# A change to a kernel

A Trainium2 kernel in Tile. Each change is traced through the code before it is run; then its result is given, and at the end why.

## The inputs

The reference program's inputs, by name, type and shape:

~~~text
x: float32 [1250, 512]
src: int32 [40000]
dst: int32 [40000]
L0_gnn_W_self: float32 [512, 512]
L0_gnn_W_neigh: float32 [512, 512]
L0_gnn_b: float32 [512]
L0_ffn_Wr_sp: float32 [512, 8]
L0_ffn_br_sp: float32 [8]
L0_ffn_Wr_fq: float32 [512, 8]
L0_ffn_br_fq: float32 [8]
L0_ffn_Ws1: float32 [512, 256]
L0_ffn_bs1: float32 [256]
L0_ffn_Ws2: float32 [256, 512]
L0_ffn_bs2: float32 [512]
L0_ffn_W1_sp: float32 [8, 512, 256]
L0_ffn_b1_sp: float32 [8, 256]
L0_ffn_W2_sp: float32 [8, 256, 512]
L0_ffn_b2_sp: float32 [8, 512]
L0_ffn_W1_fq: float32 [8, 512, 256]
L0_ffn_b1_fq: float32 [8, 256]
L0_ffn_W2_fq: float32 [8, 256, 512]
L0_ffn_b2_fq: float32 [8, 512]
L1_gnn_Wk: float32 [512, 256]
L1_gnn_bk: float32 [256]
L1_gnn_Wq: float32 [512, 256]
L1_gnn_bq: float32 [256]
L1_gnn_Wv: float32 [512, 256]
L1_gnn_bv: float32 [256]
L1_gnn_Wa: float32 [256, 512]
L1_gnn_ba: float32 [512]
L1_gnn_Wf: float32 [512, 512]
L1_gnn_bf: float32 [512]
L1_ffn_W_gate: float32 [512, 8]
L1_ffn_b_gate: float32 [8]
L1_ffn_W_thr: float32 [512, 1]
L1_ffn_b_thr: float32 [1]
L1_ffn_W_exp: float32 [8, 512, 512]
L1_ffn_b_exp: float32 [8, 512]
~~~

## The kernel

This version passes the check below. Parts that the changes do not touch are left out, as marked.

~~~python
from contextlib import ExitStack
import concourse.bass as bass
import concourse.tile as tile
from concourse import mybir
from concourse.bass import ds
from concourse.masks import make_identity
from concourse._compat import with_exitstack
FP = mybir.dt.float32
FR = mybir.dt.float32r
HP = mybir.dt.float16
I32 = mybir.dt.int32
U16 = mybir.dt.uint16
AF = mybir.ActivationFunctionType
OP = mybir.AluOpType
# ... lines 15 to 20 left out
E = 8
# ... lines 22 to 24 left out
TP = 125
NT = N // TP
KD = D // 128
S = 2 * NT
OV = 2 * E
NB = OV + 16 + 2 * E
SE = E - 2
# ... lines 32 to 38 left out
GC = GE // TP
EC = NE // TP
CW = 14
# ... lines 42 to 47 left out
def kernel_body(ctx: ExitStack, tc: tile.TileContext, a: dict, out: bass.AP):
    nc = tc.nc
    PS = bass.MemoryType.PSUM
    const = ctx.enter_context(tc.tile_pool(name="const", bufs=1))
    persist = ctx.enter_context(tc.tile_pool(name="persist", bufs=1))
    dram = ctx.enter_context(tc.tile_pool(name="dram", bufs=1, space=bass.MemoryType.DRAM))
    stage = ctx.enter_context(tc.tile_pool(name="stage", bufs=2))
# ... lines 55 to 60 left out
    def split(hi, lo, src, engine=nc.vector):
        nc.scalar.copy(hi, src)
        return engine.tensor_tensor(lo, src, hi.bitcast(FP), OP.subtract)
    def fill(s, *parts):
        at, shapes = 0, []
        for m in parts:
            k, c = m.shape[0] // 128, m.shape[1]
# ... lines 68 to 74 left out
    def halves(fetched, pool, which=None, first=0, by_pool=False):
        s, shapes = fetched
        r = []
        for q, (at, k, c) in enumerate(shapes):
            if which in (None, q):
                hi, lo = (pool.tile([128, k, c], FR, name=f"{n}{first + q}", tag=f"{n}{first + q}") for n in ("wh", "wl"))
                split(hi, lo, s[:, at:at + k * c].rearrange("p (k c) -> p k c", k=k), nc.gpsimd if by_pool else nc.vector)
# ... lines 82 to 97 left out
    Ysd = dram.tile([SE * XB * 128, D], FP, name="Ysd")
# ... lines 99 to 115 left out
    O = const.tile([TP, NT + 1, 2 * E], HP, name="O")
    nc.gpsimd.memset(O[:, NT, :], 0.0)
# ... lines 118 to 126 left out
    def scales(mv, i=None):
# ... lines 128 to 130 left out
        nc.vector.scalar_tensor_tensor(shift, mv[:, 0:1], -1.0, rstd, op0=OP.mult, op1=OP.mult)
# ... lines 132 to 134 left out
    def normed(i, scales, by_vector=False, pool=None):
        xn = (pool or xnp).tile([TP, D], FP, name="xn")
        if by_vector:
            nc.vector.tensor_scalar(xn, x[:, i, :], scales[0], scales[1], op0=OP.mult, op1=OP.add)
# ... lines 139 to 176 left out
    def routed(i, xt, psum):
# ... lines 178 to 186 left out
        nc.vector.tensor_scalar(lgt[:, q], dif[:, q], 0.0, -float(E), op0=OP.is_equal, op1=OP.mult)
        nc.vector.tensor_tensor(lgt[:, q], lgt[:, q], e_i[:, None, :].to_broadcast(w), OP.add)
        nc.vector.tensor_reduce(gate[:, q], lgt[:, q], AX.X, OP.min)
        nc.vector.tensor_tensor(O[:, i].rearrange("p (s e) -> p s e", s=2), lgt[:, q],
                                gate[:, q, None].to_broadcast(w), OP.is_equal)
# ... lines 192 to 205 left out
    cj = gp.tile([TP, NT * CW, GC], HP, name="cj")
    nc.vector.tensor_copy(cj, ci[:, :, None].to_broadcast([TP, NT * CW, GC]))
    C = gp.tile([126, NT, NC], FR, name="C")
    Js = [gp.tile([TP, NT, W, GC], HP, name=f"J{q}") for q in range(4)]
# ... lines 210 to 218 left out
    with gctx as ph:
        pss = ph.enter_context(tc.tile_pool(name="pss", bufs=4, space=PS))
# ... lines 221 to 254 left out
        nc.vector.tensor_scalar(hi, ids_i[:, 0, :], 1.0 / TP, -0.496, op0=OP.mult, op1=OP.add)
        nc.vector.tensor_scalar(hi, hi, MAGIC, MAGIC, op0=OP.add, op1=OP.subtract)
        lo = pre.tile([NG, GE], FP, name="lo")
        nc.vector.scalar_tensor_tensor(lo, hi, -float(TP), ids_i[:, 0, :], op0=OP.mult, op1=OP.add)
        nc.vector.scalar_tensor_tensor(dl, hi, float(CW), dl, op0=OP.mult, op1=OP.add)
        cells = gp.tile([TP, 2, NG, GC], HP, name="cells")
        for q, t in enumerate((dl, lo)):
# ... lines 262 to 264 left out
            nc.scalar.copy(cells[:, q].rearrange("p g c -> p c g"), pj)
        pre_ctx.close()
        wp = ph.enter_context(tc.tile_pool(name="wp", bufs=2))
# ... lines 268 to 278 left out
        def steps():
            ws = []
            for f in fetched:
                hi, lo = (wp.tile([128, KD, D], FR, name=n, tag=n) for n in ("wh", "wl"))
                for k in range(KD):
                    part = f[0][:, k * D:(k + 1) * D]
                    nc.scalar.copy(hi[:, k, :], part)
# ... lines 286 to 290 left out
            for i in range(NT):
                lhs = ahead
                for q, w in enumerate(ws):
# ... lines 294 to 300 left out
                    else:
                        nc.scalar.copy(x[:, i, :], p[:TP])
# ... lines 303 to 308 left out
        def finish(j, pa, deg):
# ... lines 310 to 315 left out
            nc.vector.scalar_tensor_tensor(x[:, j, :], pa, rdeg, x[:, j, :], op0=OP.mult, op1=OP.add)
# ... lines 317 to 320 left out
        with tc.If(bad_v == 0) as cond:
            with ExitStack() as arm:
                with tc.tile_pool(name="oh", bufs=4) as oh, \
                        tc.tile_pool(name="psc", bufs=4, space=PS) as psc:
# ... lines 325 to 330 left out
                    def merge(g, pc, base):
                        win = C[:TP, :, ds(base, W)]
                        if g % 2 == 0:
                            nc.tensor.matmul(pc, identr[:TP, :TP], win, start=False, stop=True)
                            nc.scalar.copy(win, pc)
# ... lines 336 to 338 left out
                    for g in range(NG):
# ... lines 340 to 346 left out
                        shape = [TP, NT, CW, GC]
                        nc.vector.tensor_tensor(
                            J[:, :, :CW, :], cj.rearrange("p (i d) c -> p i d c", d=CW),
                            cells[:, 0, g, None, None, :].to_broadcast(shape), OP.is_equal)
                        L = oh.tile([TP, TP, GC], HP, name="L")
                        nc.vector.tensor_tensor(
                            L, cj[:, :TP], cells[:, 1, g, None, :].to_broadcast([TP, TP, GC]), OP.is_equal)
# ... lines 354 to 369 left out
                with tc.tile_pool(name="ctp", bufs=2) as ctp, tc.tile_pool(name="psct", bufs=4, space=PS) as psct:
# ... lines 371 to 398 left out
        with cond.Else():
            with ExitStack() as arm:
# ... lines 401 to 418 left out
                for j in range(NT):
                    pc = psc.tile([TP, 3, BANK], FP, name="spc")
                    for c in range(EC):
                        od = oh.tile([TP, TP], HP, name="od")
                        nc.vector.tensor_scalar(od, cols[:, tok(j)], ids[:, 1, c:c + 1], None, op0=OP.is_equal)
                        os_ = flats[c % 2][:, :N]
                        nc.vector.tensor_scalar(os_, cols[:, :N], ids[:, 0, c:c + 1], None, op0=OP.is_equal)
# ... lines 426 to 453 left out
    def stacked_rows(pool, rows, name):
        n = sum(r.shape[0] for r in rows)
        s = xnp.tile([n, D], FP, name="stk", tag="xn")
        at = 0
        for r in rows:
            nc.sync.dma_start(s[at:at + r.shape[0]], r)
            at += r.shape[0]
        t = pool.tile([96, D], FR, name=name)
        nc.vector.memset(t.bitcast(FP), 0.0)
        for q in (0, 64):
            nc.scalar.copy(t[q:q + n], s)
        nc.vector.tensor_tensor(t[32:32 + n], s, t[:n].bitcast(FP), OP.subtract)
        return t
    def stacked_gates(pool, G, n, psum, name):
        t = pool.tile([96, NP], FR, name=name)
        nc.gpsimd.memset(t.bitcast(FP), 0.0)
        for i0 in range(0, NT, 4):
            ni = min(4, NT - i0)
            pt = psum.tile([128, BANK], FP, name="ptg", tag="sm")
            for i in range(ni):
                nc.tensor.transpose(pt[:n, tok(i)], G[:, i0 + i, :], ident[:TP, :TP])
            src, c = pt[:n, :ni * TP], slice(i0 * TP, (i0 + ni) * TP)
            for q in range(2):
                nc.scalar.copy(t[32 * q:32 * q + n, c], src)
# ... lines 478 to 482 left out
    pss = psctx.enter_context(tc.tile_pool(name="bps", bufs=8, space=PS))
    with ExitStack() as ph:
# ... lines 485 to 518 left out
        def second_product(h, w2, dst):
            y = ep.tile([128, 2, D], FP, name="y", tag="y")
            for b in range(2):
# ... lines 522 to 525 left out
                nc.scalar.copy(y[:, b, :], p)
# ... lines 527 to 547 left out
        fp = fr.enter_context(tc.tile_pool(name="fp", bufs=1))
        with tc.high_priority():
# ... lines 550 to 558 left out
            ones, below = (room[:, 256 + 64 * q:256 + 64 * (q + 1)].bitcast(HP)[:, :TP] for q in range(2))
# ... lines 560 to 568 left out
            node = room[:, 680:680 + S // 2].bitcast(HP)
            nc.vector.tensor_copy(node, node_i)
            unit0 = shared_in(0)
            ws1, = halves(f_sh, ep, 0, by_pool=True)
# ... lines 573 to 578 left out
        colsS = fp.tile([TP, 128, S], HP, name="colsS")
        for q in range(4):
            c = slice(q * 32, (q + 1) * 32)
            nc.scalar.copy(colsS[:, c], cols_i[:, c, None].to_broadcast([TP, 32, S]))
        with tc.high_priority():
            O8 = O[:, :NT].rearrange("p i (s e) -> p (i s) e", s=2)
            pr = pss.tile([TP, NT + 1, 2 * E], FP, name="prk", tag="sm")
            nc.tensor.matmul(pr, below, O, start=True, stop=False)
            for i in range(NT):
                nc.tensor.matmul(pr[:, i + 1:], ones, O[:, i:i + 1, :].to_broadcast([TP, NT - i, 2 * E]),
# ... lines 589 to 591 left out
            nc.vector.tensor_tensor(t8, O8, pr[:, :NT].rearrange("p i (s e) -> p (i s) e", s=2), OP.mult)
            nc.vector.tensor_reduce(rank, t8, AX.X, OP.add)
            blk = fp.tile([TP, S], FP, name="blk")
            nc.vector.tensor_scalar(blk, rank, 1.0 / 128, -0.498, op0=OP.mult, op1=OP.add)
            nc.vector.tensor_scalar(blk, blk, MAGIC, MAGIC, op0=OP.add, op1=OP.subtract)
            row = fp.tile([TP, S], HP, name="row")
            nc.vector.scalar_tensor_tensor(row, blk, -128.0, rank, op0=OP.mult, op1=OP.add)
            more = fp.tile([TP, 2 * E], FP, name="more")
            nc.vector.tensor_scalar(more, pr[:, NT], 1.0, 1.0 / 256, op0=OP.max, op1=OP.mult)
# ... lines 601 to 603 left out
            nc.vector.tensor_tensor(tm, tri, more[:, None, :].to_broadcast([TP, 2 * E, 2 * E]), OP.mult)
# ... lines 605 to 607 left out
            nc.vector.tensor_scalar(step[:, 0], cols[:, :2 * E], 2.0, None, op0=OP.mult)
            nc.vector.tensor_scalar(step[:, 0, E:], step[:, 0, E:], 16.0, None, op0=OP.add)
            nc.vector.tensor_tensor(step[:, 1], ends, more, OP.subtract)
            nc.vector.tensor_scalar(step[:, 1], step[:, 1], 2.0, OV - 2.0, op0=OP.mult, op1=OP.add)
            nc.vector.tensor_tensor(step[:, 1], step[:, 1], step[:, 0], OP.subtract)
            first = fp.tile([TP, 2, S], FP, name="first")
            for q in range(2):
                nc.vector.tensor_tensor(
                    t8.rearrange("p (i s) e -> p i (s e)", s=2), O[:, :NT],
                    step[:, q, None, :].to_broadcast([TP, NT, 2 * E]), OP.mult)
                nc.vector.tensor_reduce(first[:, q], t8, AX.X, OP.add)
            far = fp.tile([TP, S], FP, name="far")
            nc.vector.scalar_tensor_tensor(far, blk, 1.5, first[:, 1], op0=OP.is_gt, op1=OP.mult)
            nc.vector.tensor_tensor(blk, blk, first[:, 0], OP.add)
            blkh = fp.tile([TP, S], HP, name="blkh")
            nc.vector.tensor_tensor(blkh, blk, far, OP.add)
            R = fp.tile([TP, 128, S], HP, name="R")
            nc.vector.tensor_tensor(R, colsS, row[:, None, :].to_broadcast([TP, 128, S]), OP.is_equal)
            B = fp.tile([TP, NB, S], HP, name="B")
            nc.vector.tensor_tensor(B, colsS[:, :NB], blkh[:, None, :].to_broadcast([TP, NB, S]), OP.is_equal)
            nc.vector.tensor_tensor(B, B, node[:, None, :].to_broadcast([TP, NB, S]), OP.mult)
# ... lines 629 to 634 left out
        with tc.high_priority(2000):
            pli = pss.tile([128, NB], FP, name="pli", tag="sm")
            for s in range(S):
                nc.tensor.matmul(pli, R[:, :, s], B[:, :, s], start=(s == 0), stop=(s == S - 1))
            nc.vector.tensor_copy(list_i, pli)
# ... lines 640 to 651 left out
        def biases():
            nc.vector.scalar_tensor_tensor(rank, blkh, 128.0, row, op0=OP.mult, op1=OP.add)
# ... lines 654 to 656 left out
            G = fp.tile([TP, NT, 2 * E + 1], FP, name="G")
            nc.vector.memset(G[:, :, 2 * E:], 1.0)
            nc.vector.tensor_tensor(t8, O8, gate[:, :, None].to_broadcast(wideS), OP.mult)
            nc.vector.tensor_copy(G[:, :, :2 * E], t8.rearrange("p (i s) e -> p i (s e)", s=2))
            return (stacked_gates(bp, G, 2 * E + 1, pss, "Gs"),
# ... lines 662 to 672 left out
        def weights(z):
            st = stages[z % 4]
            if order[z] is None:
                return of_any(nc.values_load(regs2[0:1, 1:2], engines=SPe, max_val=2 * E - 1, **why), st)
            return early[z] if z in early else fetch(st, a["W1_all"][order[z]], a["W2_all"][order[z]]), b1[:, order[z] + 1, :]
        def bring(z):
            return weights(z) + (rows_of(list_i[:, block(z):block(z) + 2]),)
        def gather(i):
# ... lines 681 to 684 left out
            nc.vector.scalar_tensor_tensor(x[:, i, :], yg, gate[:, c:c + 1], x[:, i, :], op0=OP.mult, op1=OP.add)
        got = [bring(z) for z in range(3)]
        def first(z):
            xs = turned(got[z][2])
            w1, = halves(got[z][0], ep, 0, by_pool=z == 0)
# ... lines 690 to 699 left out
        ws2, = halves(f_sh, bp, 1, by_pool=True)
# ... lines 701 to 704 left out
        for z in range(n):
# ... lines 706 to 722 left out
            if z == n - 1:
                wqk = halves(f_qk, wq, by_pool=True)
                wv, = halves(f_v, wq, first=2, by_pool=True)
# ... lines 726 to 748 left out
    with ExitStack() as fr:
        f2 = fr.enter_context(tc.tile_pool(name="df2", bufs=3, side="right"))
        fp = fr.enter_context(tc.tile_pool(name="dfp", bufs=1, side="right"))
# ... lines 752 to 762 left out
        def summed(i):
# ... lines 764 to 767 left out
            with tc.issue_after(last[0]) if last else ExitStack():
                nc.vector.scalar_tensor_tensor(x[:, i, :], yg, gate[:, c:c + 1], x[:, i, :], op0=OP.mult, op1=OP.add)
# ... lines 770 to 837 left out
    gc = gctx.enter_context(tc.tile_pool(name="gc", bufs=1, side="right"))
# ... lines 839 to 861 left out
    def score(s):
# ... lines 863 to 878 left out
        nc.vector.scalar_tensor_tensor(ex[:, :, :n], ex[:, :, :n], 3.0e38,
                                       CTs[t, j][:, None, :n].to_broadcast([TP, 2, n]), op0=OP.min, op1=OP.mult)
        return ex
    def weighed(t, pr, po):
# ... lines 883 to 887 left out
        for q in range(2):
# ... lines 889 to 891 left out
            if t < 2:
                nc.scalar.copy(den[m][r, :n], w)
# ... lines 894 to 896 left out
    def shares(t, m):
# ... lines 898 to 903 left out
        if t < 2:
# ... lines 905 to 911 left out
            nc.gpsimd.tensor_tensor(num[m], num[m], den[m], OP.mult)
        else:
            nc.vector.reciprocal(den[m][:, :n], den[m][:, :n])
            nc.vector.tensor_tensor(num[m][:, :n], num[m][:, :n], den[m][:, :n], OP.mult)
        nc.scalar.copy(oT[t][0][:, m, :n], num[m][:, :n])
# ... lines 917 to 949 left out
    def prepared_gates():
# ... lines 951 to 953 left out
        nc.sync.dma_start(s[:, :, E:], a["L1_ffn_W_thr"].rearrange("(k p) e -> p k e", p=128))
        g["w"] = [gc.tile([128, (KD - 1) * E1 + 128], FR, name=f"wg{q}") for q in range(2)]
        for t in g["w"]:
            nc.gpsimd.memset(t[:, KD * E1:].bitcast(FP), 0.0)
        s = s.rearrange("p k e -> p (k e)")
        nc.vector.tensor_copy(g["w"][0][:, :KD * E1], s)
        nc.gpsimd.tensor_tensor(g["w"][1][:, :KD * E1], s, g["w"][0][:, :KD * E1].bitcast(FP), OP.subtract)
        g["b"] = gc.tile([TP, E1], FP, name="bg")
        nc.sync.dma_start(g["b"][:, :E], a["L1_ffn_b_gate"][None, :].to_broadcast([TP, E]))
        nc.sync.dma_start(g["b"][:, E:], a["L1_ffn_b_thr"][None, :].to_broadcast([TP, 1]))
        ints = gc.tile([TP, 128], I32, name="gints")
        nc.gpsimd.iota(ints, pattern=[[1, 128]], base=0, channel_multiplier=0)
        g["cols"] = gc.tile([TP, 128], FP, name="gcols")
        nc.vector.tensor_copy(g["cols"], ints)
        g["colsh"] = gc.tile([TP, 128], HP, name="gcolsh")
        nc.vector.tensor_copy(g["colsh"], ints)
        g["cols1"] = gc.tile([TP, 128], HP, name="gcols1")
        nc.vector.tensor_scalar(g["cols1"], g["cols"], 1.0, None, op0=OP.add)
        nint = gc.tile([TP, NT], I32, name="nint")
        nc.gpsimd.iota(nint, pattern=[[TP, NT]], base=0, channel_multiplier=1)
        g["node"] = gc.tile([TP, NT], HP, name="gnode")
        nc.vector.tensor_copy(g["node"], nint)
        g["ones"], g["below"] = (gc.tile([TP, TP], HP, name=f"g{n}") for n in ("ones", "below"))
        nc.gpsimd.memset(g["ones"], 1.0)
        nc.gpsimd.affine_select(g["below"], g["ones"], pattern=[[1, TP]], compare_op=OP.is_gt, fill=0.0,
                                base=0, channel_multiplier=-1)
        g["tri"] = gc.tile([1, SE, SE], FP, name="gtri")
        nc.gpsimd.memset(g["tri"], 1.0)
        nc.gpsimd.affine_select(g["tri"], g["tri"], pattern=[[1, SE], [-1, SE]], compare_op=OP.is_ge, fill=0.0,
                                base=0, channel_multiplier=0)
        return g
    AHEAD = 3
    ex_pool = lctx.enter_context(tc.tile_pool(name="dex", bufs=5))
    exs = {s: score(s) for s in range(AHEAD)}
    later = []
    for s, (t, pr, j) in enumerate(steps):
        if s == 8:
            f_a = fetch(stage, a["L1_gnn_Wa"])
            f_f = fetch(stage, a["L1_gnn_Wf"])
            todo = [(wa, f_a, k) for k in range(2)] + [(wf, f_f, k) for k in range(KD)]
        if s % 4 == 3 and s > 12 and todo:
            part(*todo.pop(0))
        if s in (40, 45, 50):
            clear((NB - OV) // 4 + (s - 40) // 5)
        if s == 50:
            gs = prepared_gates()
            w_next = [fetch(stage, a["L1_ffn_W_exp"][e]) for e in range(2)]
        if s + AHEAD < len(steps):
            exs[s + AHEAD] = score(s + AHEAD)
        n = THIRDS[t][1]
        if j == 0:
            po = bank("po")
        for q in range(2):
            nc.tensor.matmul(po[q * 64:(q + 1) * 64, :n], V[:, j, pr, q:q + 2, :], exs[s][:, q, :n],
                             start=(j == 0), stop=(j == NT - 1))
        del exs[s]
        if j == NT - 1:
            weighed(t, pr, po)
            if pr % 2:
                shares(t, pr // 2)
            if later:
                for fn, u in later.pop(0):
                    fn(tt, u, bank)
            if pr == 3 and t < 2:
                later = [[]] * t + [[(out_a, f) for f in range(KD)]] + [[(out_f, u), (out_f, u + 1)] for u in (0, 2) if t == 0]
                tt = t
    out_f(1, 0, bank)
    out_f(1, 1, bank)
    lctx.close()
    actx.close()
    xn2d = dram.tile([N, D], FP, name="xn2d")
    with ExitStack() as ph:
        lp = ph.enter_context(tc.tile_pool(name="lp", bufs=1))
        xctx = ExitStack()
        fx = xctx.enter_context(tc.tile_pool(name="fx", bufs=4, side="right"))
        pss = ph.enter_context(tc.tile_pool(name="lps", bufs=8, space=PS))
        xTh, xTl = (lp.tile([128, KD, NP], FR, name=n) for n in ("gxTh", "gxTl"))
        for t in (xTh, xTl):
            nc.gpsimd.memset(t[:, :, N:].bitcast(FP), 0.0)
        W1 = lp.tile([TP, NT, E1], FP, name="W1")
# ... lines 1034 to 1039 stand in the diff
                src = f[0][:, k * D:(k + 1) * D]
                if by_pool:
                    nc.vector.tensor_copy(hi[:, k, :], src)
                    nc.gpsimd.tensor_tensor(lo[:, k, :], src, hi[:, k, :].bitcast(FP), OP.subtract)
                else:
                    split(hi[:, k, :], lo[:, k, :], src)
            return hi, lo
        def turn(i):
            xn = normed(i, (kept[:, i, 0:1], kept[:, i, 1:2]), i % 2, fx)
            nc.sync.dma_start(xn2d[tok(i), :], xn)
            transposed(xTh[:, :, tok(i)], xTl[:, :, tok(i)], xn, pss)
        def logits(t):
            c0, n, ni = THIRDS[t]
            w = COLS[t]
            p = sm(pss, "plg")
            mm3(p[:, :w], [tuple(t[:, k * E1:k * E1 + 128] for t in gs["w"]) for k in range(KD)],
                [(xTh[:, k, c0:c0 + w], xTl[:, k, c0:c0 + w]) for k in range(KD)])
            lg = fx.tile([E1, 500], FP, name="lg", bufs=2)
            nc.scalar.copy(lg[:, :n], p[:E1, :n])
            i0 = c0 // TP
            pl = pss.tile([TP, 4, E1], FP, name="gpl", tag="sm")
            for i in range(ni):
                nc.tensor.transpose(pl[:, i, :], lg[:, tok(i)], ident[:E1, :E1])
            nc.vector.tensor_tensor(W1[:, i0:i0 + ni], pl[:, :ni], gs["b"][:, None].to_broadcast([TP, ni, E1]), OP.add)
        def gating(i0, i1):
            t, n = slice(i0, i1), i1 - i0
            w8 = [TP, n, E]
            g, th = W1[:, t, :E], W1[:, t, E:E + 1]
            mx, den = (lp.tile([TP, NT], FP, name=nm)[:, :n] for nm in (f"gmx{i0}", f"gden{i0}"))
            nc.vector.tensor_reduce(mx, g, AX.X, OP.max)
            nc.vector.tensor_tensor(g, g, mx[:, :, None].to_broadcast(w8), OP.subtract)
            nc.vector.tensor_scalar(th, th, -1.0, None, op0=OP.mult)
            nc.scalar.activation(W1[:, t], W1[:, t], AF.Exp)
            nc.vector.tensor_reduce(den, g, AX.X, OP.add)
            nc.vector.reciprocal(den, den)
            nc.vector.tensor_scalar(th, th, 1.0, None, op0=OP.add)
            nc.vector.reciprocal(th, th)
            nc.vector.tensor_scalar(th, th, 0.25, None, op0=OP.mult)
            gg = G[:, t]
            nc.vector.tensor_tensor(gg, g, den[:, :, None].to_broadcast(w8), OP.mult)
            nc.vector.tensor_tensor(gg, gg, th.to_broadcast(w8), OP.subtract)
            nc.vector.tensor_scalar(gg, gg, 0.0, None, op0=OP.max)
            nc.vector.tensor_scalar(O[:, t], gg[:, :, 1:1 + SE], 0.0, None, op0=OP.is_gt)
            nc.vector.tensor_reduce(den, gg, AX.X, OP.add)
            nc.vector.scalar_tensor_tensor(den, den, 0.0, den, op0=OP.is_equal, op1=OP.add)
            nc.vector.reciprocal(den, den)
            nc.vector.tensor_tensor(gg, gg, den[:, :, None].to_broadcast(w8), OP.mult)
        def free_bank(name):
            return sm(pss, name)
        def dense(e, w, i):
            p = sm(pss, "pe")
            mm3(p, [(xTh[:, k, wide(i)], xTl[:, k, wide(i)]) for k in range(KD)],
                [(w[0][:, k, :], w[1][:, k, :]) for k in range(KD)])
            nc.vector.scalar_tensor_tensor(x[:, i, :], p[:TP], G[:, i, e:e + 1], x[:, i, :], op0=OP.mult, op1=OP.add)
        w = weights(w_next[0], lp, by_pool=True)
        turn(0)
        turn(1)
        for f in range(KD):
            out_a(2, f, free_bank)
        turn(2)
        turn(3)
        out_f(1, 2, free_bank)
        out_f(1, 3, free_bank)
        logits(0)
        out_f(2, 0, free_bank)
# ... lines 1105 to 1116 stand in the diff
        qp = ph.enter_context(tc.tile_pool(name="gq", bufs=1))
        q2 = ph.enter_context(tc.tile_pool(name="gq2", bufs=2))
        wp = ph.enter_context(tc.tile_pool(name="lwp", bufs=2))
        shape = [TP, NT, SE]
        pr = pss.tile([TP, NT + 1, SE], FP, name="gprk", tag="sm")
        nc.tensor.matmul(pr, gs["below"], O, start=True, stop=False)
# ... lines 1123 to 1129 stand in the diff
        blk = qp.tile(shape, FP, name="gblk")
        nc.vector.tensor_scalar(blk, rank, 1.0 / 128, -0.498, op0=OP.mult, op1=OP.add)
# ... lines 1132 to 1139 stand in the diff
        nc.vector.tensor_tensor(B, gs["colsh"][:, None, None, :XB].to_broadcast([TP, NT, SE, XB]),
                                blkh[:, :, :, None].to_broadcast([TP, NT, SE, XB]), OP.is_equal)
        nc.vector.tensor_tensor(B, B, gs["node"][:, :, None, None].to_broadcast([TP, NT, SE, XB]), OP.mult)
# ... lines 1143 to 1154 stand in the diff
        slots = qp.tile(shape, FP, name="gslots")
        nc.vector.scalar_tensor_tensor(slots, rank, -1.0, O[:, :NT], op0=OP.add, op1=OP.add)
        first = qp.tile([TP, SE], FP, name="gfirst")
        nc.vector.tensor_scalar(first, gs["cols"][:, :SE], XB * 128.0, None, op0=OP.mult)
        place = qp.tile(shape, I32, name="gplace")
        nc.vector.scalar_tensor_tensor(place, slots, 0.0, first[:, None, :].to_broadcast(shape), op0=OP.max, op1=OP.add)
        MAXB = SE * (XB - XS)
        more = qp.tile([1, SE], FP, name="gmore")
        nc.vector.tensor_scalar(more, pr[0:1, NT], XS * 128.0, 1.0 / 128, op0=OP.max, op1=OP.mult)
        nc.vector.tensor_scalar(more, more, 0.496 - XS, MAGIC, op0=OP.add, op1=OP.add)
        nc.vector.tensor_scalar(more, more, MAGIC, None, op0=OP.subtract)
        tm = qp.tile([1, SE, SE], FP, name="gtm")
        nc.vector.tensor_tensor(tm, gs["tri"], more[:, None, :].to_broadcast([1, SE, SE]), OP.mult)
        ends = qp.tile([1, SE], FP, name="gends")
        nc.vector.tensor_reduce(ends, tm, AX.X, OP.add)
        own = qp.tile([1, MAXB, SE], FP, name="gown")
        nc.vector.tensor_tensor(own, ends[:, None, :].to_broadcast([1, MAXB, SE]),
                                gs["cols"][0:1, :MAXB, None].to_broadcast([1, MAXB, SE]), OP.is_le)
        num = qp.tile([1, 1 + 2 * MAXB], FP, name="gnum")
        nc.vector.tensor_copy(num[:, 0:1], ends[:, SE - 1:])
        ex, un = num[:, 1:1 + MAXB], num[:, 1 + MAXB:]
        nc.vector.tensor_reduce(ex, own, AX.X, OP.add)
        nc.vector.tensor_tensor(own, own, more[:, None, :].to_broadcast([1, MAXB, SE]), OP.mult)
        nc.vector.tensor_reduce(un, own, AX.X, OP.add)
        nc.vector.tensor_tensor(un, gs["cols"][0:1, :MAXB], un, OP.subtract)
        nc.vector.scalar_tensor_tensor(un, ex, float(XB), un, op0=OP.mult, op1=OP.add)
        nc.vector.tensor_scalar(un, un, float(XS), SE * XB - 1.0, op0=OP.add, op1=OP.min)
        nc.vector.tensor_scalar(ex, ex, SE - 1.0, None, op0=OP.min)
        regs3 = qp.tile([1, 1 + 2 * MAXB], I32, name="regs3")
        nc.vector.tensor_copy(regs3, num)
        def rows_of(col):
            xg = q2.tile([128, D], FR, name="gxg", tag="gxg", bufs=7)
            nc.gpsimd.indirect_dma_start(xg.bitcast(FP), None, xn2d[:, :], bass.IndirectOffsetOnAxis(ap=col, axis=0))
            return xg
        def turned(xg):
            pt = pss.tile([128, KD, 128], FR, name="gptx", tag="sm")
            for k in range(KD):
                nc.tensor.transpose(pt[:, k, :], xg[:, k * 128:(k + 1) * 128], identr)
            xs = [q2.tile([128, KD, 128], FR, name=f"gxs{q}", tag=f"gxs{q}", bufs=3) for q in range(2)]
            r = split(*xs, pt.bitcast(FP))
            return xs, r
        def product(xs, w, dst):
            p = sm(pss, "pe")
            mm3(p, [(xs[0][:, k, :], xs[1][:, k, :]) for k in range(KD)], [(w[0][:, k, :], w[1][:, k, :]) for k in range(KD)])
            y = q2.tile([128, D], FP, name="gy", tag="gy", bufs=3)
            nc.scalar.copy(y, p)
            nc.sync.dma_start(dst, y)
        def fetched_back(e, i):
            yg = q2.tile([TP, D], FP, name="gyg", tag="gyg", bufs=6)
            nc.gpsimd.indirect_dma_start(yg, None, Ysd[:(e + 1) * XB * 128, :],
                                         bass.IndirectOffsetOnAxis(ap=place[:, i, e:e + 1], axis=0))
            return yg, e, i
        def combine(yg, e, i):
            nc.vector.scalar_tensor_tensor(x[:, i, :], yg, G[:, i, e + 1:e + 2], x[:, i, :], op0=OP.mult, op1=OP.add)
        units = [(e, b) for e in range(SE) for b in range(XS)]
        asked = 0
        def ask(n):
            nonlocal asked
            for e, b in units[asked:asked + n]:
                got.append(rows_of(list_i[:, e * XB + b:e * XB + b + 1]))
            asked += n
        got = []
# ... lines 1217 to 1230 stand in the diff
            ex = nc.values_load(regs3[0:1, ds(k + 1, 1)], engines=[mybir.EngineType.SP], max_val=SE - 1, **why)
            un = nc.values_load(regs3[0:1, ds(k + 1 + MAXB, 1)], engines=[mybir.EngineType.SP, DVE], max_val=SE * XB - 1, **why)
            f = fetch(stage, a["L1_ffn_W_exp"][ds(ex + 1, 1)].rearrange("o r c -> (o r) c"))
            cur = q2.tile([128, 1], I32, name="gcur", tag="gcur")
            nc.vector.tensor_copy(cur, list_i[:, ds(un, 1)])
            product(turned(rows_of(cur))[0], weights(f, wp), Ysd[ds(un * 128, 128), :])
        waiting, back = [], []
        for at, (e, b) in enumerate(units):
            ask(1)
            cur = nxt
            if got:
                nxt, r = turned(got.pop(0))
            product(cur, w_cur, Ysd[(e * XB + b) * 128:(e * XB + b + 1) * 128, :])
            with tc.issue_after(r.ins):
                while len(back) > 4 or back and not waiting:
                    combine(*back.pop(0))
            for _ in range(2):
                if waiting:
                    back.append(fetched_back(*waiting.pop(0)))
            if b == 1:
                w_after = weights(w_next[e + 2], wp)
                if e + 3 < E:
                    w_next.append(fetch(stage, a["L1_ffn_W_exp"][e + 3]))
            if b == 2:
                if e + 5 < NT:
                    dense(0, w, e + 5)
                if e > 0:
                    waiting += [(e - 1, i) for i in range(NT)]
            if b == XS - 1:
                w_cur = w_after
                for i in range(2 * e, min(NT, 2 * e + 2)):
                    p = sm(pss, "pb")
                    nc.tensor.matmul(p, Gs[:, wide(i)], bexp, start=True, stop=True)
                    nc.vector.tensor_tensor(x[:, i, :], x[:, i, :], p[:TP], OP.add)
        waiting += [(SE - 1, i) for i in range(NT)]
        waiting.sort(key=lambda t: t[1])
        for i in range(NT):
            for y in back:
                combine(*y)
            back = []
            while waiting and waiting[0][1] <= i:
                combine(*fetched_back(*waiting.pop(0)))
            dense(E - 1, w_cur, i)
            nc.sync.dma_start(out[tok(i), :], x[:, i, :])
    gctx.close()
_OUT = (N, D)
def kernel(**inputs):
    import numpy as _np
    import concourse.bacc as _bacc
    import concourse.tile as _tile
    from concourse import mybir as _mybir
    from concourse.bass_utils import run_bass_kernel_spmd as _run
    v = {n: _np.asarray(x) for n, x in inputs.items()}
    def cols(b):
        return b.reshape(b.shape[0], -1, 128).transpose(2, 0, 1)
    v["W_selfT"] = v.pop("L0_gnn_W_self").T
    v["W_neighT"] = v.pop("L0_gnn_W_neigh").T
    v["b1_rows"] = cols(_np.concatenate(
        [v.pop("L0_ffn_bs1")[None], v.pop("L0_ffn_b1_sp"), v.pop("L0_ffn_b1_fq")])).transpose(1, 0, 2)
    for q in (1, 2):
        v[f"W{q}_all"] = _np.concatenate([v.pop(f"L0_ffn_W{q}_{s}") for s in ("sp", "fq")])
    for n in ("bq", "bk", "ba"):
        v[f"{n}_cols"] = cols(v.pop(f"L1_gnn_{n}")[None])[:, 0]
    nc = _bacc.Bacc("TRN2", target_bir_lowering=False, num_devices=1)
    arrays, args = {}, {}
    for name, x in v.items():
        x = _np.ascontiguousarray(x)
        arrays[f"in_{name}_dram"] = x
        args[name] = nc.dram_tensor(f"in_{name}_dram", x.shape, _mybir.dt.from_np(x.dtype),
                                    kind="ExternalInput").ap()
    out = nc.dram_tensor("out_0_dram", _OUT, _mybir.dt.float32, kind="ExternalOutput").ap()
    with _tile.TileContext(nc) as tc:
        kernel_body(tc, args, out)
    r = _run(nc, [arrays], core_ids=[0])
    return r.results[0]["out_0_dram"]
~~~

## The check

Each version is built for the chip and then run in the instruction-level simulator with its race detector on. The run must end, and the outputs must be finite and agree with the reference within bounds. A version can fail by a data race, a semaphore race, a deadlock, NaN or inf, wrong values, a read of memory that it has not written, or a refusal by the build. The simulator fills memory that was never written with NaN and refuses most reads of bytes that still belong to an earlier tile. Tile gives a tile its slot at its first write; tiles of one tag take their slots in the order in which the code first writes them, while other ready work may be reordered; a deadlock over slots is found when the kernel is built.

## Change 1, to the kernel above

~~~diff
--- before.py
+++ after.py
@@ -1034,6 +1034,8 @@
         G = lp.tile([TP, NT, E], FP, name="gG")
         O = lp.tile([TP, NT + 1, SE], HP, name="gO")
         nc.gpsimd.memset(O[:, NT, :], 0.0)
+        colsN = lp.tile([TP, 128, NT], HP, name="colsN")
+        nc.scalar.copy(colsN, gs["cols1"][:, :, None].to_broadcast([TP, 128, NT]))
         def weights(f, pool, by_pool=False):
             hi, lo = (pool.tile([128, KD, D], FR, name=n, tag=n) for n in ("wh", "wl"))
             for k in range(KD):
@@ -1105,12 +1107,13 @@
         out_f(2, 1, free_bank)
         for i in range(4, 8):
             turn(i)
+        dense(0, w, 0)
         logits(1)
         gating(0, 8)
         turn(8)
         turn(9)
+        dense(0, w, 1)
         logits(2)
-        dense(0, w, 0)
         gating(8, NT)
         xctx.close()
         octx.close()
@@ -1123,7 +1126,6 @@
         for i in range(NT):
             nc.tensor.matmul(pr[:, i + 1:], gs["ones"], O[:, i:i + 1, :].to_broadcast([TP, NT - i, SE]),
                              start=False, stop=(i == NT - 1))
-        dense(0, w, 1)
         dense(0, w, 2)
         rank = qp.tile(shape, FP, name="grank")
         nc.vector.tensor_copy(rank, pr[:, :NT])
@@ -1132,8 +1134,8 @@
         nc.vector.tensor_scalar(blk, blk, MAGIC, MAGIC, op0=OP.add, op1=OP.subtract)
         row = qp.tile(shape, FP, name="grow")
         nc.vector.scalar_tensor_tensor(row, blk, -128.0, rank, op0=OP.mult, op1=OP.add)
-        row1 = qp.tile(shape, HP, name="grow1")
-        nc.vector.scalar_tensor_tensor(row1, row, 1.0, O[:, :NT], op0=OP.add, op1=OP.mult)
+        row1 = qp.tile([TP, SE, NT], HP, name="grow1")
+        nc.vector.scalar_tensor_tensor(row1.rearrange("p e i -> p i e"), row, 1.0, O[:, :NT], op0=OP.add, op1=OP.mult)
         blkh = qp.tile(shape, HP, name="gblkh")
         nc.vector.tensor_copy(blkh, blk)
         B = qp.tile([TP, NT, SE, XB], HP, name="gB")
@@ -1143,12 +1145,11 @@
         list_i = qp.tile([128, SE * XB], I32, name="glist")
         pli = pss.tile([128, SE * XB], FP, name="gpli", tag="sm")
         def rows_list(e):
-            R = q2.tile([TP, NT, 128], HP, name="gR")
-            nc.vector.tensor_tensor(R, gs["cols1"][:, None, :].to_broadcast([TP, NT, 128]),
-                                    row1[:, :, e, None].to_broadcast([TP, NT, 128]), OP.is_equal)
+            R = q2.tile([TP, 128, NT], HP, name="gR")
+            nc.vector.tensor_tensor(R, colsN, row1[:, None, e, :].to_broadcast([TP, 128, NT]), OP.is_equal)
             c = slice(e * XB, (e + 1) * XB)
             for i in range(NT):
-                nc.tensor.matmul(pli[:, c], R[:, i, :], B[:, i, e, :], start=(i == 0), stop=(i == NT - 1))
+                nc.tensor.matmul(pli[:, c], R[:, :, i], B[:, i, e, :], start=(i == 0), stop=(i == NT - 1))
             nc.vector.tensor_copy(list_i[:, c], pli[:, c])
         rows_list(0)
         dense(0, w, 3)
@@ -1217,14 +1218,13 @@
         ask(XS)
         for e in range(1, SE):
             rows_list(e)
-            if e == 2:
-                dense(0, w, 4)
-        w_cur = weights(w_next[1], wp)
+        w_cur = weights(w_next[1], wp, by_pool=True)
         w_next.append(fetch(stage, a["L1_ffn_W_exp"][2]))
         ask(1)
         Gs = stacked_gates(qp, G, E, pss, "gGs")
         bexp = stacked_rows(qp, [a["L1_ffn_b_exp"]], "bexp")
         nxt, _ = turned(got.pop(0))
+        dense(0, w, 4)
         why = dict(min_val=0, skip_runtime_bounds_check_because="clamped above")
         n_ov = nc.values_load(regs3[0:1, 0:1], max_val=MAXB, **why)
         with tc.For_i(0, n_ov, 1) as k:
~~~

### Trace

**Step 1. The diff, hunk by hunk.**
- Hunk 1 adds `colsN`, [TP, 128, NT] HP in pool `lp`. ScalarE fills it from `gs["cols1"]`.
- Hunk 2 moves `dense(0, w, 0)` from after `logits(2)` to before `logits(1)` and `gating(0, 8)`. It moves `dense(0, w, 1)` up to just before `logits(2)`. Touched, beside the matmul operands: a PSUM tile from `sm` for each, `G[:, 0, 0:1]`, `G[:, 1, 0:1]`, `x[:, 0, :]`, `x[:, 1, :]`.
- Hunk 3 removes the old place of `dense(0, w, 1)`, after the `gprk` matmuls.
- Hunk 4 makes `row1` [TP, SE, NT], written through a rearranged view.
- Hunk 5 makes `R` [TP, 128, NT], built from `colsN` and `row1`; the matmul takes `R[:, :, i]`.
- Hunk 6 passes `by_pool=True` to `weights(w_next[1], wp)` and moves `dense(0, w, 4)` behind `turned`.

**Step 2. `colsN`.** Is the source written first? `gs = prepared_gates()` runs at `s == 50` in the loop over `steps`, and there `nc.vector.tensor_scalar(g["cols1"], g["cols"], 1.0, None, op0=OP.add)` writes all 128 columns. The copy's input view is [TP, 128, 1], broadcast to [TP, 128, NT]. It gives `colsN[p, c, i] = c + 1`, with values 1 to 128, exact in fp16. Both operands are in SBUF, where ScalarE may read and write. The turns reach 9 and `THIRDS` has three parts, so NT looks like 10 and the tile takes about 2560 bytes per partition. The pool totals cannot be formed from the printed lines, and this growth is small.

**Step 3. `row1` and `R`.** Does the transposed layout keep the meaning? `row1.rearrange("p e i -> p i e")` is [TP, NT, SE], matching `row` and `O[:, :NT]`; only free dims are permuted, so partitions still come from dim 0. `row1[:, None, e, :]` is [TP, 1, NT] broadcast over 128. Therefore `R[p, c, i]` is 1 where `c + 1 == row1[p, e, i]`, which is the old `R[p, i, c]`. At i = 0, i = 5 and i = NT - 1 the stationary operand `R[:, :, i]` is [125, 128] with an element step of NT, and the moving operand `B[:, i, e, :]` is [125, XB]. Output rows remain 128, and start and stop are unchanged. The step along the partition lies inside the tensor's row. A column step of that size is even within the range the Trainium skill gives for fast weight load on its tensor-engine page, so the view holds up.

**Step 4. `dense(0, w, 0)` at its new place.** What does it read? The body is
`nc.vector.scalar_tensor_tensor(x[:, i, :], p[:TP], G[:, i, e:e + 1], x[:, i, :], op0=OP.mult, op1=OP.add)`.
With e = 0 and i = 0 the scalar is `G[:, 0, 0:1]`. Which `G` is this? `G = lp.tile([TP, NT, E], FP, name="gG")` stands at the head of this phase; the `G` in `biases()` is local to that function. `dense` therefore reads `gG`.

Who writes `gG`? The printed writer is `gating`: `gg = G[:, t]`, then `nc.vector.tensor_tensor(gg, g, den[...], OP.mult)`. Its calls are `gating(0, 8)` and `gating(8, NT)`. The new order is:
1. `w = weights(w_next[0], lp, by_pool=True)`, `turn(0)`, `turn(1)`, the `out_a` calls, `turn(2)`, `turn(3)`.
2. `out_f(1, 2, ...)`, `out_f(1, 3, ...)`, `logits(0)`, `out_f(2, 0, ...)`, `out_f(2, 1, ...)`.
3. `turn(4)` to `turn(7)`.
4. `dense(0, w, 0)`.
5. `logits(1)`, `gating(0, 8)`.

**Step 5. Could anything in items 1 to 3 write `gG`?** `turn` writes `xn`, `xn2d`, a PSUM tile, `xTh` and `xTl`. `logits(0)` writes its PSUM tile `p`, `lg`, `pl` and `W1[:, 0:4]`: raw logits with bias, in a different tile. `weights` writes only `wh` and `wl`. The bodies of `out_a` and `out_f` are left out, but they are called from the `steps` loop before `gG` exists, with the bank function as their only late argument, and no printed line hands them `G`. The lines between `lp.tile` for `gG` and `def weights` are visible in the hunk: `O`, a memset of `O[:, NT, :]`, and `colsN`. None of them writes `G`.

**Step 6. Can scheduling put `gating(0, 8)` first?** Tile records dependencies by the order of accesses in the trace. A read at item 4 followed by a write at item 5 is a write-after-read: the gating must wait for the dense. No edge makes the dense wait for the gating. In the code before the change, `dense(0, w, 0)` followed `gating(0, 8)` and the edge was read-after-write. Here the scalar is fetched from bytes that nobody has written for this tile. On top of that, a tile gets its slot at its first write, and the read precedes it. Either the bytes are NaN-filled memory or they belong to an earlier tile. Both are an unwritten or stale read on every schedule.

**Step 7. Would NaN in an output come earlier?** The bad value would pass through the multiply into `x[:, 0, :]` and later reach `out`. The read of `G[:, 0, 0:1]` comes first, so the read is the first event.

**Step 8. `dense(0, w, 1)`.** Its new place follows `gating(0, 8)`, which writes `G[:, 0:8]`, so `G[:, 1, 0:1]` is ready. It reads `xTh[:, k, wide(1)]`, and `turn(0)` to `turn(7)` have all been traced. If `wide(1)` spans 128 columns from 125 it ends at 253, inside `turn(2)`. For tile 0, `wide(0)` reaches into `turn(1)`, also traced. Those operands are in order.

**Step 9. Hunk 6.** `by_pool=True` selects a VectorE copy and a GpSimd subtract. All operands are SBUF tiles, so the rule against GpSimd in PSUM is not touched. Tags `wh` and `wl` in `wp` are used as before. `dense(0, w, 4)` reads `w` in `lp`, `G[:, 4, 0:1]` and `x[:, 4, :]`, all long written. The unit loop takes `dense(0, w, e + 5)` from 5 upward, so tile 4 is added once. The first `rows_list` calls no longer have a dense between them; `R` in `q2` has two slots, each freed by its NT matmuls, which wait for nothing later.

**Step 10. Weighing.** The layout change of `R`, `row1` and `colsN` is consistent, and the moves of tiles 1 and 4 are covered by earlier writes. The move of tile 0 is not: `G[:, 0, 0:1]` is consumed ahead of `gating(0, 8)`, its only printed writer, on every schedule. The forecast is a refused read of memory that was never written for this tile. A build that stops over the missing slot is the lesser alternative, with NaN after that.

Verdict before the run: it reads memory that it has not written, or goes out of bounds (chance of passing: 3 in 100).

### Result

The version read memory that it had not written, or went out of bounds.

~~~text
RuntimeError: Attempt to read data for sbuf tensor gG_28332 (id: 4358) accessed memory that's potentially conflicting with
  - V_26282 (line 829, id: 4072)
~~~

## Trying a fix

Steps 4 to 6 already found this fault. The message's `gG_28332` is the `G` that `dense(0, w, 0)` reads ahead of `gating(0, 8)`, and `V_26282` from line 829 is the earlier tile whose bytes that read meets. The repair has to put this dense behind `gating(0, 8)`.

~~~diff
--- before.py
+++ after.py
@@ -1108,7 +1108,7 @@
         for i in range(4, 8):
             turn(i)
-        dense(0, w, 0)
         logits(1)
         gating(0, 8)
+        dense(0, w, 0)
         turn(8)
         turn(9)
~~~

With the dense directly behind `gating(0, 8)`, `G[:, 0, 0:1]` is written before it is read, and tile 0 is still added once, ahead of `logits(2)` as the change intended. No tile is added by the patch. What remains is the other moved lines, and whether `stage` and the `sm` slots still turn over in the new order. Those looked sound in the trace, so a pass is likely. Chance of passing: 85 in 100.

The patched version passed the check.

The run confirms that the moved `dense(0, w, 0)` closes the fault and that the rest of change 1 passes with it; the patched version was not run on a chip, and no run tested another hunk alone. The patch cures the fault. It gives up the place ahead of `logits(1)`; behind `turn(8)` would serve too. "has to put this dense behind" is too strong: only its last instruction reads `G`.

## Why change 1 failed

The deciding rule comes from code order: the per-partition gate must be written before the instruction that takes it as its scalar. Before the change, `dense(0, w, 0)` stood after `logits(2)`, hence after `gating(0, 8)`, and that order protected the read. A chip would be harmed too: by the code the product would be scaled by leftover bytes and added into `x[:, 0, :]`, which goes to `out` (not run).

The trace in hindsight. The forecast of the trace was right. Step 4 decided it by naming `gating` as the printed writer of `gG`, and step 6 gave the direction of the dependency.

Step 9 is false in "The first `rows_list` calls no longer have a dense between them". `dense(0, w, 3)` still stands between `rows_list(0)` and `rows_list(1)`; the removed call stood after `rows_list(2)`.

Step 5 rested partly on the left-out bodies of `out_a` and `out_f`. Step 2 inferred the value of NT, since `NT = N // TP` is printed but `N` is not, and step 8 inferred the columns of `wide`, whose definition is not printed.

The result settles step 6's open choice: the bytes belonged to an earlier tile. It also rules out the build stop that step 10 kept as an alternative. The pass of the patched version bears out steps 2, 3 and 8 as far as the check reaches, since `colsN`, the new layout and the early `dense(0, w, 1)` are still in it.

To carry over. When a helper that combines a matmul with an epilogue is moved earlier to fill a gap, check every operand of the epilogue, the per-partition scalar included, against the call that writes it, not only the matmul inputs.
